# Moving the node-degree, segment-end and row-start preparation for the GAT layers from just after layer 0 to just before the layer-2 edge loop, on the Vector and Tensor engines

A Trainium2 kernel in raw Bass, reviewed for correctness before it was run.

## The reference

~~~python
import numpy as np
import jax
import jax.numpy as jnp
def _softmax(x, axis=-1):
    return jax.nn.softmax(x, axis=axis)
def _gelu(x):
    return jax.nn.gelu(x, approximate=True)
def _silu(x):
    return jax.nn.silu(x)
def _sigmoid(x):
    return jax.nn.sigmoid(x)
def _layernorm(x, axis=-1, eps=1e-05):
    m = jnp.mean(x, axis=axis, keepdims=True)
    v = jnp.var(x, axis=axis, keepdims=True)
    return (x - m) / jnp.sqrt(v + eps)
def _scatter_add(tgt, idx, src, axis=0):
    return tgt.at[idx].add(src)
def _segment_sum(src, seg, n):
    return jax.ops.segment_sum(src, seg, n)
kernel_name = 'mk_gnn_resnorm_d4_gnn_r32_5fd1a9'
def setup_inputs(seed: int=0):
    np.random.seed(seed)
    _w = jnp.asarray
    def _rec_inputs():
        import jax
        import jax.numpy as jnp
        _gk = jax.random.key(seed)
        x = -0.0005121 + 1.001 * jax.random.normal(jax.random.fold_in(_gk, 1), (3125, 64), jnp.float32)
        _s = jax.random.randint(jax.random.fold_in(_gk, 2), (25000,), 0, 3125, jnp.int32)
        _d = jax.random.randint(jax.random.fold_in(_gk, 3), (25000,), 0, 3125, jnp.int32)
        _loop = jnp.arange(3125, dtype=jnp.int32)
        src = jnp.concatenate([_s, _d, _loop])
        dst = jnp.concatenate([_d, _s, _loop])
        _o = jnp.argsort(dst, stable=True)
        src = src[_o]
        dst = dst[_o]
        edge_attr_8 = 0.000398945 + 1.00003 * jax.random.normal(jax.random.fold_in(_gk, 12), (53125, 8), jnp.float32)
        edge_type_16 = jax.random.randint(jax.random.fold_in(_gk, 14), (53125,), 0, 16, jnp.int32)
        edge_type_9 = jax.random.randint(jax.random.fold_in(_gk, 15), (53125,), 0, 9, jnp.int32)
        return (x, src, dst, edge_attr_8, edge_type_16, edge_type_9)
    x, src, dst, edge_attr_8, edge_type_16, edge_type_9 = _rec_inputs()
    def _L0_gnn_setup():
        import jax, jax.numpy as jnp
        import numpy as np
        N_NODES = 50000
        E_EDGES = 25000
        IN_F = 64
        OUT_F = 64
        EDGE_F = 8
        key = jax.random.key(seed)
        ks = jax.random.split(key, 6)
        x = jax.random.normal(ks[0], (N_NODES, IN_F), dtype=jnp.float32)
        edge_index = jax.random.randint(ks[1], (2, E_EDGES), 0, N_NODES, dtype=jnp.int64)
        edge_attr = jax.random.normal(ks[2], (E_EDGES, EDGE_F), dtype=jnp.float32)
        fan_in1 = 2 * IN_F + EDGE_F
        W1 = jax.random.normal(ks[3], (fan_in1, OUT_F), dtype=jnp.float32) / np.sqrt(fan_in1)
        b1 = jnp.zeros((OUT_F,), dtype=jnp.float32)
        W2 = jax.random.normal(ks[4], (OUT_F, OUT_F), dtype=jnp.float32) / np.sqrt(OUT_F)
        b2 = jnp.zeros((OUT_F,), dtype=jnp.float32)
        return {'x': x, 'edge_index': edge_index, 'edge_attr': edge_attr, 'W1': W1, 'b1': b1, 'W2': W2, 'b2': b2}
    _L0_gnn_all = _L0_gnn_setup()
    _L0_gnn_in = {k: v for k, v in _L0_gnn_all.items() if k in ('W1', 'b1', 'W2', 'b2')}
    del _L0_gnn_all
    def _L1_gnn_setup():
        import jax, jax.numpy as jnp
        import numpy as np
        N_NODES = 3125
        HIDDEN = 64
        N_REL = 9
        N_LAYERS = 3
        N_EDGES = 31250
        key = jax.random.key(seed)
        k1, k2, k3, k4, k5 = jax.random.split(key, 5)
        edge_index = jax.random.randint(k1, (2, N_EDGES), 0, N_NODES, dtype=jnp.int64)
        edge_type = jax.random.randint(k2, (N_EDGES,), 0, N_REL, dtype=jnp.int64)
        embeddings = jax.random.uniform(k3, (N_NODES, HIDDEN), dtype=jnp.float32)
        weights = jax.random.uniform(k4, (N_LAYERS, 2 * N_REL, HIDDEN, HIDDEN), dtype=jnp.float32)
        biases = jax.random.uniform(k5, (N_LAYERS, 2 * N_REL, HIDDEN), dtype=jnp.float32)
        return {'edge_index': edge_index, 'edge_type': edge_type, 'embeddings': embeddings, 'weights': weights, 'biases': biases}
    _L1_gnn_all = _L1_gnn_setup()
    _L1_gnn_in = {k: v for k, v in _L1_gnn_all.items() if k in ('weights', 'biases')}
    del _L1_gnn_all
    def _L2_gnn_setup():
        import jax, jax.numpy as jnp
        import numpy as np
        N_NODES = 3125
        N_EDGES = 50000
        IN_FEAT = 64
        OUT_FEAT = 64
        NUM_RELS = 16
        key = jax.random.key(seed)
        k1, k2, k3, k4, k5 = jax.random.split(key, 5)
        feat = jax.random.normal(k1, (N_NODES, IN_FEAT), dtype=jnp.float32)
        weight = jax.random.normal(k2, (NUM_RELS, IN_FEAT, OUT_FEAT), dtype=jnp.float32)
        src = jax.random.randint(k3, (N_EDGES,), 0, N_NODES, dtype=jnp.int32)
        dst = jax.random.randint(k4, (N_EDGES,), 0, N_NODES, dtype=jnp.int32)
        etypes = jax.random.randint(k5, (N_EDGES,), 0, NUM_RELS, dtype=jnp.int32)
        return {'feat': feat, 'weight': weight, 'src': src, 'dst': dst, 'etypes': etypes}
    _L2_gnn_all = _L2_gnn_setup()
    _L2_gnn_in = {k: v for k, v in _L2_gnn_all.items() if k in ('weight',)}
    del _L2_gnn_all
    def _L3_gnn_setup():
        import jax, jax.numpy as jnp
        import numpy as np
        N_NODES = 50000
        N_EDGES = 25000
        D = 64
        NEG_SLOPE = 0.2
        def _gat_conv(x, src, dst, W, a_src, a_dst, b, n_nodes):
            h = x @ W
            alpha_s = h @ a_src
            alpha_d = h @ a_dst
            e = alpha_s[src] + alpha_d[dst]
            e = jnp.where(e > 0, e, NEG_SLOPE * e)
            m = jax.ops.segment_max(e, dst, num_segments=n_nodes)
            m = jnp.where(jnp.isfinite(m), m, 0.0)
            ex = jnp.exp(e - m[dst])
            s = jax.ops.segment_sum(ex, dst, num_segments=n_nodes)
            alpha = ex / (s[dst] + 1e-16)
            out = jax.ops.segment_sum(alpha[:, None] * h[src], dst, num_segments=n_nodes)
            return out + b
        def _add_self_loops(edge_index, n_nodes):
            loop = jnp.arange(n_nodes, dtype=edge_index.dtype)
            src = jnp.concatenate([edge_index[0], loop])
            dst = jnp.concatenate([edge_index[1], loop])
            return (src, dst)
        key = jax.random.key(seed)
        ks = jax.random.split(key, 16)
        x = jax.random.normal(ks[0], (N_NODES, D), dtype=jnp.float32)
        edge_index = jax.random.randint(ks[1], (2, N_EDGES), 0, N_NODES, dtype=jnp.int32)
        sc = 1.0 / np.sqrt(D)
        def lin(k):
            return jax.random.uniform(k, (D, D), jnp.float32, -sc, sc)
        def att(k):
            return jax.random.uniform(k, (D,), jnp.float32, -sc, sc)
        return {'x': x, 'edge_index': edge_index, 'W1': lin(ks[2]), 'a1s': att(ks[3]), 'a1d': att(ks[4]), 'b1': jnp.zeros((D,), jnp.float32), 'W2': lin(ks[5]), 'a2s': att(ks[6]), 'a2d': att(ks[7]), 'b2': jnp.zeros((D,), jnp.float32), 'W3': lin(ks[8]), 'a3s': att(ks[9]), 'a3d': att(ks[10]), 'b3': jnp.zeros((D,), jnp.float32)}
    _L3_gnn_all = _L3_gnn_setup()
    _L3_gnn_in = {k: v for k, v in _L3_gnn_all.items() if k in ('W1', 'a1s', 'a1d', 'b1', 'W2', 'a2s', 'a2d', 'b2', 'W3', 'a3s', 'a3d', 'b3')}
    del _L3_gnn_all
    return {'x': x, 'src': src, 'dst': dst, 'edge_attr_8': edge_attr_8, 'edge_type_16': edge_type_16, 'edge_type_9': edge_type_9, 'L0_gnn_W1': _L0_gnn_in['W1'], 'L0_gnn_b1': _L0_gnn_in['b1'], 'L0_gnn_W2': _L0_gnn_in['W2'], 'L0_gnn_b2': _L0_gnn_in['b2'], 'L1_gnn_weights': _L1_gnn_in['weights'], 'L1_gnn_biases': _L1_gnn_in['biases'], 'L2_gnn_weight': _L2_gnn_in['weight'], 'L3_gnn_W1': _L3_gnn_in['W1'], 'L3_gnn_a1s': _L3_gnn_in['a1s'], 'L3_gnn_a1d': _L3_gnn_in['a1d'], 'L3_gnn_b1': _L3_gnn_in['b1'], 'L3_gnn_W2': _L3_gnn_in['W2'], 'L3_gnn_a2s': _L3_gnn_in['a2s'], 'L3_gnn_a2d': _L3_gnn_in['a2d'], 'L3_gnn_b2': _L3_gnn_in['b2'], 'L3_gnn_W3': _L3_gnn_in['W3'], 'L3_gnn_a3s': _L3_gnn_in['a3s'], 'L3_gnn_a3d': _L3_gnn_in['a3d'], 'L3_gnn_b3': _L3_gnn_in['b3']}
def reference(x, src, dst, edge_attr_8, edge_type_16, edge_type_9, L0_gnn_W1, L0_gnn_b1, L0_gnn_W2, L0_gnn_b2, L1_gnn_weights, L1_gnn_biases, L2_gnn_weight, L3_gnn_W1, L3_gnn_a1s, L3_gnn_a1d, L3_gnn_b1, L3_gnn_W2, L3_gnn_a2s, L3_gnn_a2d, L3_gnn_b2, L3_gnn_W3, L3_gnn_a3s, L3_gnn_a3d, L3_gnn_b3):
    import jax
    import jax.numpy as jnp
    def _L0_gnn_ref(x, edge_index, edge_attr, W1, b1, W2, b2):
        import jax, jax.numpy as jnp
        import numpy as np
        N_NODES = 50000
        E_EDGES = 25000
        IN_F = 64
        OUT_F = 64
        EDGE_F = 8
        src, dst = (edge_index[0], edge_index[1])
        msg_input = jnp.concatenate([x[src], x[dst], edge_attr], axis=1)
        h = jax.nn.relu(msg_input @ W1 + b1)
        msg = h @ W2 + b2
        out = jax.ops.segment_sum(msg, dst, num_segments=x.shape[0])
        return out
    def _L1_gnn_ref(edge_index, edge_type, embeddings, weights, biases):
        import jax, jax.numpy as jnp
        import numpy as np
        N_NODES = 3125
        HIDDEN = 64
        N_REL = 9
        N_LAYERS = 3
        N_EDGES = 31250
        N, E = embeddings.shape
        L = weights.shape[0]
        R = weights.shape[1] // 2
        idx0 = edge_index[0]
        idx1 = edge_index[1]
        rel0 = edge_type
        rel1 = edge_type + R
        output = embeddings
        for l in range(L):
            T = jnp.einsum('ne,reo->rno', embeddings, weights[l])
            m0 = T[rel0, idx0] + biases[l][rel0]
            m1 = T[rel1, idx1] + biases[l][rel1]
            m = jnp.concatenate([m0, m1], axis=0)
            d = jnp.concatenate([idx0, idx1], axis=0)
            s = jax.ops.segment_sum(m, d, num_segments=N)
            cnt = jax.ops.segment_sum(jnp.ones((d.shape[0],), m.dtype), d, num_segments=N)
            hidden = jnp.where(cnt[:, None] > 0, s / jnp.maximum(cnt, 1.0)[:, None], 0.0)
            if l + 1 < L:
                hidden = jax.nn.relu(hidden)
            output = hidden
        return output
    def _L2_gnn_ref(feat, weight, src, dst, etypes):
        import jax, jax.numpy as jnp
        import numpy as np
        N_NODES = 3125
        N_EDGES = 50000
        IN_FEAT = 64
        OUT_FEAT = 64
        NUM_RELS = 16
        n_nodes = feat.shape[0]
        h_rel = jnp.einsum('nf,rfo->rno', feat, weight)
        msg = h_rel[etypes, src]
        out = jax.ops.segment_sum(msg, dst, num_segments=n_nodes)
        return out
    def _L3_gnn_ref(x, edge_index, W1, a1s, a1d, b1, W2, a2s, a2d, b2, W3, a3s, a3d, b3):
        import jax, jax.numpy as jnp
        import numpy as np
        N_NODES = 50000
        N_EDGES = 25000
        D = 64
        NEG_SLOPE = 0.2
        def _gat_conv(x, src, dst, W, a_src, a_dst, b, n_nodes):
            h = x @ W
            alpha_s = h @ a_src
            alpha_d = h @ a_dst
            e = alpha_s[src] + alpha_d[dst]
            e = jnp.where(e > 0, e, NEG_SLOPE * e)
            m = jax.ops.segment_max(e, dst, num_segments=n_nodes)
            m = jnp.where(jnp.isfinite(m), m, 0.0)
            ex = jnp.exp(e - m[dst])
            s = jax.ops.segment_sum(ex, dst, num_segments=n_nodes)
            alpha = ex / (s[dst] + 1e-16)
            out = jax.ops.segment_sum(alpha[:, None] * h[src], dst, num_segments=n_nodes)
            return out + b
        def _add_self_loops(edge_index, n_nodes):
            loop = jnp.arange(n_nodes, dtype=edge_index.dtype)
            src = jnp.concatenate([edge_index[0], loop])
            dst = jnp.concatenate([edge_index[1], loop])
            return (src, dst)
        n = x.shape[0]
        src, dst = _add_self_loops(edge_index, n)
        h = _gat_conv(x, src, dst, W1, a1s, a1d, b1, n)
        h = jax.nn.relu(h)
        h = _gat_conv(h, src, dst, W2, a2s, a2d, b2, n)
        h = jax.nn.relu(h)
        return _gat_conv(h, src, dst, W3, a3s, a3d, b3, n)
    edge_index = jnp.stack([src, dst])
    x = _layernorm(x + _L0_gnn_ref(x, edge_index, edge_attr_8, L0_gnn_W1, L0_gnn_b1, L0_gnn_W2, L0_gnn_b2), axis=-1)
    x = _layernorm(x + _L1_gnn_ref(edge_index, edge_type_9, x, L1_gnn_weights, L1_gnn_biases), axis=-1)
    x = _layernorm(x + _L2_gnn_ref(x, L2_gnn_weight, src, dst, edge_type_16), axis=-1)
    x = _layernorm(x + _L3_gnn_ref(x, edge_index, L3_gnn_W1, L3_gnn_a1s, L3_gnn_a1d, L3_gnn_b1, L3_gnn_W2, L3_gnn_a2s, L3_gnn_a2d, L3_gnn_b2, L3_gnn_W3, L3_gnn_a3s, L3_gnn_a3d, L3_gnn_b3), axis=-1)
    return x
_drawn_inputs = setup_inputs
def setup_inputs(seed=0):
    import zlib
    import numpy as np
    out = dict(_drawn_inputs(seed))
    spreads = {'L0_gnn_b1': (0.0, 0.1),
     'L0_gnn_b2': (0.0, 0.1),
     'L3_gnn_b1': (0.0, 0.53),
     'L3_gnn_b2': (0.0, 0.267),
     'L3_gnn_b3': (0.0, 0.1)}
    factors = {'L3_gnn_a1s': 31.091,
     'L3_gnn_a1d': 200.0,
     'L3_gnn_a2s': 64.0,
     'L3_gnn_a2d': 200.0,
     'L3_gnn_a3s': 171.417,
     'L3_gnn_a3d': 200.0}
    for name, (base, spread) in spreads.items():
        noise = np.random.default_rng([zlib.crc32(name.encode()), seed]).standard_normal(out[name].shape)
        drawn = base * np.exp(spread * noise) if base else spread * noise
        out[name] = jnp.asarray(drawn.astype(out[name].dtype))
    for name, factor in factors.items():
        out[name] = (out[name] * factor).astype(out[name].dtype)
    return out
~~~

## The kernel before

This version passed the check below.

Parts that the change does not touch are left out, as marked.

~~~python
import concourse.bass as bass
from concourse import mybir
from contextlib import ExitStack
N, F, E, NREL, NTYPE = 3125, 64, 53125, 9, 16
P = 128
BLOCKS = -(-N // P)
NP_ = BLOCKS * P
TILES = -(-E // P)
EP = TILES * P
STEPS = TILES + BLOCKS - 1
TROW = TILES // 4
SROW = STEPS // 4
GS = 4
GROUPS = STEPS // GS
RING = 20
START = RING - GROUPS % RING
OUTER = (START + GROUPS) // RING
HOTS = 10
OWN_ROWS = 11
BATCH = 5 * GS
BATCHES = STEPS // BATCH
SPAN = 5 * GS
FRONT = 8 * GS
ACC0 = F + 1 + NREL
GW = F + 1
BIG = 1e30
EPS = 1e-5
def gnn_kernel(nc, x, ints, prev_dst, attr_t, w0_pq, w0_attr, w0_out, w1, w2, w3, w3_t, a3, b3, out):
    fp32, bf16, i32 = mybir.dt.float32, mybir.dt.bfloat16, mybir.dt.int32
    ALU, ACT, AX = mybir.AluOpType, mybir.ActivationFunctionType, mybir.AxisListType
    ds = bass.ds
    src_rows = nc.dram_tensor("src_rows", [NP_, F], fp32).ap()
    rel_rows = nc.dram_tensor("rel_rows", [NP_ * NTYPE, F], fp32).ap()
    gat_rows = [nc.dram_tensor(f"gat_rows{n}", [NP_, F], fp32).ap() for n in range(3)]
    keys = nc.dram_tensor("keys", [STEPS * P + 1, 1], fp32).ap()
    attr_parts = nc.dram_tensor("attr_parts", [3 * 8, EP], bf16).ap()
    sorted_edges = nc.dram_tensor("sorted_edges", [EP, 12], fp32).ap()
    sorted_ints = nc.dram_tensor("sorted_ints", [4, EP], i32).ap()
    sorted_attr = nc.dram_tensor("sorted_attr", [8, EP], fp32).ap()
    seg_max = nc.dram_tensor("seg_max", [STEPS * P + 1, 1], fp32).ap()
    ctx = ExitStack()
    with ctx:
        def sb(name, shape, dt=fp32):
            return ctx.enter_context(nc.sbuf_tensor(name, shape, dt))
        sems = {}
        def S(name):
            if name not in sems:
                sems[name] = ctx.enter_context(nc.semaphore(name))
# ... lines 49 to 105 left out
        X = sb("X", [P, BLOCKS * F])
        xt_area = sb("xt_area", [P, NP_])
        XT = xt_area[0:F + 1, :]
# ... lines 109 to 133 left out
        PS = ctx.enter_context(nc.psum_tensor("PS", [P, 8 * 512], fp32))
# ... lines 135 to 139 left out
        PARTS = 5 * GS * 3 * ACC0 // 2
# ... lines 141 to 185 left out
        ORDER = {"l0": 0, "l2": GROUPS, "gat": 2 * GROUPS}
        XG = [min(4, BLOCKS - 4 * q) for q in range(-(-BLOCKS // 4))]
# ... lines 188 to 212 left out
        def _(sp):
# ... lines 214 to 278 left out
            sp.dma_start(keys[1:STEPS * P + 1, :].rearrange("(q f) o -> q (f o)", q=SROW),
                         scan[:, :]).then_inc(S("keys_out"), 16)
            sp.dma_start(seg_max[STEPS * P:STEPS * P + 1, :], small[0:1, 1:2]).then_inc(S("keys_out"), 16)
            sp.wait_ge(S("keys_out"), 48)
            sp.dma_start(seg_start[:, :], keys[0:STEPS * P, :].rearrange("(q f) o -> q (f o)", q=SROW))\
              .then_inc(S("prev_key"), 16)
            sp.wait_ge(S("attr_out"), 32)
            tile_of = row_values(tile_row, mybir.EngineType.SP, TILES - 1)
# ... lines 287 to 300 left out
            for n in range(3):
# ... lines 302 to 315 left out
                sp.dma_start(seg_max[0:STEPS * P, :].rearrange("(q f) o -> q (f o)", q=SROW),
                             scan[:, :]).then_inc(S("seg_max_out"), 16)
            sp.wait_ge(S("ln_done"), 4)
            full = N // P
# ... lines 320 to 324 left out
        def _(pool):
# ... lines 326 to 342 left out
            pool.memset(ones[:, :], 1.0)
            pool.memset(upper[:, :], 1.0).then_inc(S("filled"), 1)
            pool.wait_ge(S("filled"), 1)
            for m in (ident, ident_bf):
# ... lines 347 to 365 left out
            pool.memset(small[:, 2:3], EPS)
            pool.memset(carry[:, :], -BIG).then_inc(S("presets"), 1)
            def gathers(li, table, freed, before=0, between=None):
                def group(o, k):
                    if not isinstance(o, int) or group_no(o, k) >= RING:
# ... lines 371 to 403 left out
            for h in range(2):
# ... lines 405 to 408 left out
                pool.tensor_tensor(attr_split[:, 2 * w:3 * w], attr_half, attr_split[:, w:2 * w],
                                   ALU.subtract).then_inc(S("attr_split"), 1)
            pool.wait_ge(S("presets"), 1)
            pool.wait_ge(S("steps_ready"), 1)
# ... lines 413 to 434 left out
        def _(act):
            A = nc.scalar
# ... lines 437 to 575 left out
        def _(dve):
            V = nc.vector
# ... lines 578 to 587 left out
            link(V.tensor_tensor(disorder, dst_i, prev_sb, ALU.is_lt))
            V.tensor_reduce(small[0:TROW, 4:5], disorder, axis=AX.X, op=ALU.add).then_inc(S("order_counted"), 1)
            dve.wait_ge(S("order_psum"), 1)
            V.tensor_scalar(unsorted_i, bank(7, 0, 1, 1), 1.0, None, ALU.min).then_inc(S("order_known"), 1)
            dve.wait_ge(S("order_known"), 1)
            with dve.If(in_disorder(mybir.EngineType.DVE) > 0):
# ... lines 594 to 598 left out
                def edge_hots(sort_wait):
                    V.tensor_scalar(lo_hi_i[:, 0:1], record[:, 1:2].bitcast(i32), P - 1, None, ALU.bitwise_and)
                    sort_wait(V.tensor_scalar(lo_hi_i[:, 1:2], record[:, 1:2].bitcast(i32), 7, None,
                                              ALU.arith_shift_right))
                    V.tensor_copy(dst_col, record[:, 1:2].bitcast(i32))
# ... lines 604 to 607 left out
                V.memset(place, 0.0)
                V.tensor_scalar(below, upper[:, :], -1.0, 1.0, ALU.mult, ALU.add).then_inc(S("sort_free"), 1)
                with dve.Fori(1, TILES + 1) as t:
                    n_sort[0] = 0
# ... lines 612 to 655 left out
            V.tensor_tensor(dst_rest, dst_i, dst_hi, ALU.subtract)
            V.tensor_tensor(src_rest, src_i, src_hi_bf, ALU.subtract).then_inc(S("edge_parts"), 1)
            dve.wait_ge(S("prev_block"), 1)
            first, end = small[0:TROW, 12:16], small[0:TROW, 16:20]
# ... lines 660 to 681 left out
            V.tensor_copy(type9[:, :], bank(6, 0, STEPS))
            V.scalar_tensor_tensor(out=rel_idx[:, 0:STEPS], in0=src_idx[:, 0:STEPS], scalar=float(NTYPE),
                                   in1=bank(5, 0, STEPS), op0=ALU.mult, op1=ALU.add)
            link(V.scalar_tensor_tensor(out=node_loc[:, :], in0=blk, scalar=-float(P),
                                        in1=bank(3, 0, STEPS), op0=ALU.mult, op1=ALU.add))
            V.tensor_scalar(node_loc_bf[:, :], node_loc[:, :], -1.0, float(P), ALU.max, ALU.min)
            hi_i, lo_i = itmp[:, 0:STEPS], itmp[:, STEPS:2 * STEPS]
            V.tensor_scalar(hi_i, src_idx[:, 0:STEPS], 7, None, ALU.arith_shift_right)
            V.tensor_scalar(lo_i, src_idx[:, 0:STEPS], P - 1, None, ALU.bitwise_and)
            link(V.tensor_scalar(tmp, node_loc[:, :], 0.0, None, ALU.is_ge))
            link(V.scalar_tensor_tensor(out=vld, in0=node_loc[:, :], scalar=float(P), in1=tmp,
                                        op0=ALU.is_lt, op1=ALU.mult))
            V.tensor_copy(src_hi[:, :], hi_i)
            link(V.tensor_copy(tmp, lo_i))
            V.scalar_tensor_tensor(out=bucket[:, :], in0=src_hi[:, :], scalar=float(NREL),
                                   in1=type9[:, :], op0=ALU.mult, op1=ALU.add)
            link(V.scalar_tensor_tensor(out=tmp, in0=tmp, scalar=1.0, in1=vld, op0=ALU.add, op1=ALU.mult))
            V.tensor_scalar(src_lo[:, :], tmp, -1.0, None, ALU.add)
            V.tensor_copy(sf[:, 3 * STEPS:4 * STEPS], bank(3, 0, STEPS)).then_inc(S("dst_step"), 1)
            dve.wait_ge(S("q_read"), len(XG))
            qv = q_parts.rearrange("p (b a f) -> p b a f", a=3, f=F)
            link(V.tensor_copy(qv[:, :, 0, :], xv(nA[:, :])))
            link(V.tensor_tensor(xv(nB[:, :]), xv(nA[:, :]), qv[:, :, 0, :], ALU.subtract))
            link(V.tensor_copy(qv[:, :, 1, :], xv(nB[:, :])))
            link(V.tensor_tensor(xv(nA[:, :]), xv(nB[:, :]), qv[:, :, 1, :], ALU.subtract))
            V.tensor_copy(qv[:, :, 2, :], xv(nA[:, :])).then_inc(S("q_parts"), 1)
            dve.wait_ge(S("keys_psum"), 1)
            V.tensor_copy(scan[:, :], bank(6, 0, 512, SROW)).then_inc(S("keys_staged"), 1)
            dve.wait_ge(S("w_in"), 16 * 7)
            wp = lambda a: w0_attr_parts[0:24, a * F:(a + 1) * F]
            w_all = w0_attr_sb[0:24, :]
            link(V.tensor_copy(wp(0), w_all))
            link(V.tensor_tensor(w_all, w_all, wp(0), ALU.subtract))
            link(V.tensor_copy(wp(1), w_all))
            V.tensor_tensor(wp(2), w_all, wp(1), ALU.subtract).then_inc(S("w0_attr_ready"), 1)
            link(V.memset(acc[:, :], 0.0))
            def hots(layer, g, k, before=0):
# ... lines 719 to 723 left out
            def rest_of(layer, k, lag, value, before, g, relu=False, w=F):
                dve.wait_ge(S("part0"), ORDER[layer] + before + g + 1)
                if relu:
                    i = V.scalar_tensor_tensor(out=value, in0=value, scalar=0.0, in1=part(k - lag, 0, w),
                                               op0=ALU.max, op1=ALU.subtract)
                else:
                    i = V.tensor_tensor(value, value, part(k - lag, 0, w), ALU.subtract)
                i.then_inc(S("rest"), 1)
            def third_part(layer, k, lag, rest, before, g, w=F):
                dve.wait_ge(S("part1"), ORDER[layer] + before + g + 1)
                V.tensor_tensor(part(k - lag, 2, w), rest, part(k - lag, 1, w), ALU.subtract)\
                    .then_inc(S("parts"), 1)
            first_block = row_values(first_row, mybir.EngineType.DVE, BLOCKS - 1, 1, 8)
# ... lines 737 to 745 left out
            def l0(o, k):
                if live(o, k, 0):
# ... lines 748 to 754 left out
                    for s in range(GS):
                        at = (k % 2 * GS + s) * 226
                        i = V.tensor_scalar(bucket_hot[:, at:at + 226], iota_bf[:, :],
                                            bucket[:, ds(g * GS + s, 1)], None, ALU.is_equal)
                    i.then_inc(S("l0_hots"), 1)
                if live(o, k, 3):
                    kk = (k - 3) % 5
                    rest_of("l0", k, 3, xv(nB[:, kk * 256:kk * 256 + 256]), 0, group_no(o, k) - 3, relu=True)
                if live(o, k, 2):
                    g, kk = group_no(o, k) - 2, k - 2
                    dve.wait_ge(S(f"rows_in{kk % RING}"), rows_in_count(0, o, kk))
                    dve.wait_ge(S("l0_expanded"), g + 1)
                    reached(dve, S("parts"), g - 4)
                    V.tensor_tensor(xv(nB[:, kk % 5 * 256:kk % 5 * 256 + 256]), rows_in_slot(kk),
                                    xv(bank(2 + kk % 2, 0, 256)), ALU.add).then_inc(S("l0_pre"), 1)
                    reached(dve, S("summed"), g - 4)
                    V.tensor_tensor(part(kk, 0)[:, :, F + 1:ACC0],
                                    lane[:, 0:NREL].unsqueeze(1).to_broadcast([P, GS, NREL]),
                                    type9[:, ds(g * GS, GS)].unsqueeze(2).to_broadcast([P, GS, NREL]),
                                    ALU.is_equal)
                if live(o, k, 4):
                    kk = (k - 4) % 5
                    third_part("l0", k, 4, xv(nB[:, kk * 256:kk * 256 + 256]), 0, group_no(o, k) - 4)
                add_sums("l0", o, k, ACC0)
            pipeline(dve, l0, 6)
            dve.wait_ge(S("added"), GROUPS)
            dve.wait_ge(S("src_counts"), 1)
            cv = xv(counts[:, :], 2 * NREL)
            av = xv(acc[:, 0:BLOCKS * ACC0], ACC0)
            V.tensor_copy(cv[:, :, 0:NREL], xv(bank(6, 0, BLOCKS * NREL), NREL))
            link(V.tensor_copy(cv[:, :, NREL:], av[:, :, F + 1:]))
            link(V.tensor_reduce(col(10), cv, axis=AX.X, op=ALU.add))
            link(V.tensor_scalar(col(10), col(10), 1.0, None, ALU.max))
            V.reciprocal(col(11), col(10))
            link(V.tensor_copy(col(12), av[:, :, F]))
            V.tensor_scalar(col(13), col(12), 0.0, None, ALU.is_gt).then_inc(S("degree"), 1)
            dve.wait_ge(S("degree_psum"), 1)
            link(V.tensor_copy(col(14), bank(7, 32, 32 + BLOCKS)))
            link(V.tensor_tensor_scan(col(15), ones[:, 0:BLOCKS],
                                      col(14), 0.0, ALU.mult, ALU.add))
            link(V.tensor_tensor(col(15), col(15), col(14), ALU.subtract))
            link(V.tensor_tensor(col(15), col(15), node_base[:, :], ALU.add))
            link(V.tensor_tensor(col(15), col(15), bank(7, 0, BLOCKS), ALU.add))
            link(V.tensor_scalar(col(15), col(15), -float(STEPS * P), None, ALU.add))
            link(V.tensor_tensor(col(15), col(15), col(13), ALU.mult))
            V.tensor_scalar(end_idx[:, :], col(15), float(STEPS * P), None, ALU.add)
            dve.wait_ge(S("prev_key"), 16)
            link(V.tensor_tensor(seg_start[:, :], scan[:, :], seg_start[:, :], ALU.not_equal))
            link(V.tensor_reduce(tail[:, 0:1], seg_start[:, :], axis=AX.X, op=ALU.max))
            link(V.tensor_scalar(tail[:, 1:2], tail[:, 0:1], -BIG, None, ALU.mult))
            V.tensor_scalar(seg_start[:, :], seg_start[:, :], -BIG, None, ALU.mult)\
                .then_inc(S("row_start_in"), 1)
            dve.wait_ge(S("row_start_psum"), 1)
            link(V.tensor_copy(row_start[:, :], bank(7, 64, 64 + SROW, 1)))
            def layer_norm(n):
                link(V.tensor_reduce(col(0), xv(nA[:, :]), axis=AX.X, op=ALU.add))
                link(V.tensor_scalar(col(0), col(0), 1.0 / F, None, ALU.mult))
                link(V.tensor_tensor(xv(nA[:, :]), xv(nA[:, :]),
                                     col(0).unsqueeze(2).to_broadcast([P, BLOCKS, F]), ALU.subtract))
                link(V.tensor_tensor(nB[:, :], nA[:, :], nA[:, :], ALU.mult))
                V.tensor_reduce(col(1), xv(nB[:, :]), axis=AX.X, op=ALU.add).then_inc(S("ln_var"), 1)
                dve.wait_ge(S("ln_std"), n + 1)
                link(V.reciprocal(col(3), col(2)))
                V.tensor_tensor(xv(X[:, :]), xv(nA[:, :]),
                                col(3).unsqueeze(2).to_broadcast([P, BLOCKS, F]), ALU.mult)\
                    .then_inc(S("ln_done"), 1)
            for q in range(4):
                nb = min(8, BLOCKS - 8 * q)
                dve.wait_ge(S("out0_psum"), q + 1)
                i = V.tensor_tensor(nA[:, q * 512:q * 512 + nb * F], X[:, q * 512:q * 512 + nb * F],
                                    bank(2 + q % 2, 0, nb * F), ALU.add)
                i.then_inc(S("out0_added"), 1)
            dve.wait_ge(S("out0_added"), 4)
            layer_norm(0)
            for b in range(BLOCKS):
                dve.wait_ge(S("rel1_psum"), b + 1)
                z = relprod[:, b % 2 * 1152:(b % 2 + 1) * 1152].rearrange("p (r f) -> p r f", f=F)
                lo = (b % 2) * 3
                V.tensor_tensor(z, PS[:, lo * 512:lo * 512 + 1152].rearrange("p (r f) -> p r f", f=F),
                                cv[:, b, :].unsqueeze(2).to_broadcast([P, 2 * NREL, F]), ALU.mult)\
                    .then_inc(S("rel1_read"), 1)
                dve.wait_ge(S("rel1_read"), b + 1)
                V.tensor_reduce(nA[:, b * F:(b + 1) * F], z.rearrange("p r f -> p f r"),
                                axis=AX.X, op=ALU.add).then_inc(S("rel1_sum"), 1)
            dve.wait_ge(S("rel1_sum"), BLOCKS)
            link(V.tensor_tensor(xv(nA[:, :]), xv(nA[:, :]),
                                 col(11).unsqueeze(2).to_broadcast([P, BLOCKS, F]), ALU.mult))
            link(V.tensor_tensor(nA[:, :], nA[:, :], X[:, :], ALU.add))
            layer_norm(1)
            for b in range(BLOCKS):
                dve.wait_ge(S("rel_psum"), b + 1)
                if b >= 2:
                    dve.wait_ge(S(f"l2_table{b % 2}"), 16 * (b // 2))
                V.tensor_copy(rel_stage[:, (b % 2) * 1024:(b % 2) * 1024 + 512],
                              bank(2 + (b % 2) * 2)).then_inc(S("rel_staged_v"), 1)
            dve.wait_ge(S("rel_staged_v"), BLOCKS)
            V.memset(acc[:, :], 0.0).then_inc(S("arena_free"), 1)
            dve.wait_ge(S("arena_free"), 1)
            def l2(o, k):
                if live(o, k, 0):
                    g = group_no(o, k)
                    hots("l2", g, k)
                    reached(dve, S("l2_srcT_psum"), g - 1)
                    V.tensor_tensor(
                        hot_T[:, k % 2 * 512:k % 2 * 512 + 512].rearrange("p (s c) -> p s c", s=GS),
                        iota_bf[:, 0:P].unsqueeze(1).to_broadcast([P, GS, P]),
                        src_lo[:, ds(g * GS, GS)].unsqueeze(2).to_broadcast([P, GS, P]), ALU.is_equal)\
                        .then_inc(S("l2_hots"), 1)
                if live(o, k, 3):
                    rest_of("l2", k, 3, rows_in_slot(k - 3), 0, group_no(o, k) - 3)
                if live(o, k, 4):
                    third_part("l2", k, 4, rows_in_slot(k - 4), 0, group_no(o, k) - 4)
                add_sums("l2", o, k, F)
            pipeline(dve, l2, 6)
            dve.wait_ge(S("added"), GROUPS + GROUPS)
            link(V.tensor_tensor(nA[:, :], X[:, :], acc[:, 0:BLOCKS * F], ALU.add))
            layer_norm(2)
            def split3(dst, value, rest):
                link(V.tensor_copy(dst(0), value))
                link(V.tensor_tensor(rest, value, dst(0), ALU.subtract))
                link(V.tensor_copy(dst(1), rest))
                link(V.tensor_tensor(rest, rest, dst(1), ALU.subtract))
                return V.tensor_copy(dst(2), rest)
            for n in range(3):
                dve.wait_ge(S("gat_h"), (n + 1) * len(XG))
                hv = xv(node_h[:, :], F + 2)
                V.tensor_copy(col(4), hv[:, :, F])
                link(V.tensor_copy(col(5), hv[:, :, F + 1]))
                split3(lambda a: as_parts[:, a * BLOCKS:(a + 1) * BLOCKS], col(4), col(6))\
                    .then_inc(S("gat_as_parts"), 1)
                def pick(o, before=n * BATCHES):
                    for half in range(2):
# ... lines 887 to 894 left out
                        V.tensor_tensor(pv, pv, bank(4 + half, 0, 500).rearrange("p (s c) -> p s c", c=BLOCKS),
                                        ALU.mult).then_inc(S("gat_p1"), 1)
                        dve.wait_ge(S("gat_p1"), 2 * (before + batch) + 2)
                        V.tensor_reduce(as_edge[:, ds(batch * BATCH, BATCH)], pv, axis=AX.X, op=ALU.add)\
                            .then_inc(S("gat_picked"), 1)
                pick(0)
                with dve.Fori(1, BATCHES // 2) as o:
                    pick(o)
                dve.wait_ge(S("gat_asT_psum"), n + 1)
                V.tensor_tensor_scan(scan[:, :], seg_start[:, :], bank(6, 0, 512, SROW), -BIG,
                                     ALU.add, ALU.max).then_inc(S("gat_scan1"), 1)
                dve.wait_ge(S("gat_tail_psum"), n + 1)
                V.tensor_tensor_scan(carry[:, 1:SROW + 1], row_start[:, :], bank(7, 0, SROW, 1), -BIG,
                                     ALU.add, ALU.max).then_inc(S("gat_carry"), 1)
                dve.wait_ge(S("gat_carry_psum"), n + 1)
                link(V.tensor_copy(carry_col[:, :], bank(7, 128, 129, SROW)))
                V.tensor_tensor_scan(scan[:, :], seg_start[:, :], bank(6, 0, 512, SROW), carry_col[:, 0:1],
                                     ALU.add, ALU.max).then_inc(S("gat_scanned"), 1)
                dve.wait_ge(S("seg_node_in"), 16 * BLOCKS * (n + 1))
                link(V.tensor_tensor(col(6), seg_node[:, :], col(4), ALU.max))
                link(V.tensor_tensor(col(6), col(6), col(5), ALU.add))
                link(V.scalar_tensor_tensor(out=col(6), in0=col(6), scalar=0.2, in1=col(6),
                                            op0=ALU.mult, op1=ALU.max))
                link(V.tensor_tensor(col(7), col(4), col(5), ALU.add))
                link(V.scalar_tensor_tensor(out=col(7), in0=col(7), scalar=0.2, in1=col(7),
                                            op0=ALU.mult, op1=ALU.max))
                V.tensor_tensor(col(7), col(7), col(6), ALU.subtract).then_inc(S("gat_self_e"), 1)
                mv = adm_parts[:, :].rearrange("p (b a c) -> p b a c", a=3, c=2)
                link(split3(lambda a: mv[:, :, a, 0], col(5), col(9)))
# ... lines 924 to 928 left out
                V.tensor_copy(sv[:, :, F], col(8))
                link(V.tensor_tensor(sv[:, :, 0:F], hv[:, :, 0:F], wide(8), ALU.mult))
                def gat(o, k, before=n * GROUPS):
                    if live(o, k, 0):
                        g = group_no(o, k)
                        hots("gat", g, k, before).then_inc(S("gat_hots"), 1)
                    if live(o, k, 2):
# ... lines 936 to 942 left out
                        dve.wait_ge(S("gat_z"), 2 * (before + g) + 1)
                        V.scalar_tensor_tensor(out=z, in0=z, scalar=0.2, in1=z, op0=ALU.mult, op1=ALU.max)\
                            .then_inc(S("gat_z"), 1)
                        dve.wait_ge(S("gat_z"), 2 * (before + g) + 2)
                        V.tensor_tensor(wtmp[:, 16 + kk % 2 * GS:16 + kk % 2 * GS + GS], z, ev[:, :, 1],
                                        ALU.subtract).then_inc(S("gat_logit"), 1)
                    if live(o, k, 3):
                        rest_of("gat", k, 3, scaled_rows(k - 3), before, group_no(o, k) - 3, w=GW)
# ... lines 951 to 954 left out
                dve.wait_ge(S("added"), 2 * GROUPS + (n + 1) * GROUPS)
                link(V.tensor_scalar(col(9), sv[:, :, F], 1e-16, None, ALU.add))
                link(V.reciprocal(col(7), col(9)))
                link(V.tensor_tensor(xv(nB[:, :]), sv[:, :, 0:F], wide(7), ALU.mult))
# ... lines 959 to 968 left out
        def _(pe):
            T = nc.tensor
# ... lines 971 to 1035 left out
            for j in range(4):
                i = T.transpose(bank(6, j * P, (j + 1) * P, SROW),
                                sf[:, 3 * STEPS:4 * STEPS].rearrange("p (q j) -> p j q", j=4)[:, j, :],
                                ident[:, :])
            i.then_inc(S("keys_psum"), 1)
            def sums(layer, o, k, w, values_w, before=0):
# ... lines 1042 to 1073 left out
            pe.wait_ge(S("count_column"), 1)
            T.matmul(bank(6, 0, 226), ident_bf[:, :], zero_bf[:, 0:226], start=True, stop=False,
                     skip_group_check=True)
            def l0(o, k):
                bs = block_of(o, k, 1)
                sums("l0", o, k, ACC0, F)
                if live(o, k, 1):
                    g, kk = group_no(o, k) - 1, k - 1
                    pe.wait_ge(S("l0_hotT"), g + 1)
                    reached(pe, S("l0_pre"), g - 1)
                    pe.wait_ge(S(f"attr_in{kk % 5}"), 64 * (4 * o + kk // 5 - 1))
                    for s in range(GS):
                        ps = bank(2 + kk % 2, s * F, (s + 1) * F)
                        e = (kk % 5 * GS + s) * P
                        for a in range(3):
                            T.matmul(ps, attr_ring[0:24, e:e + P], w0_attr_parts[0:24, a * F:(a + 1) * F],
                                     start=a == 0, stop=False)
                        for a in range(3):
                            i = T.matmul(ps, hot_T[:, (kk % 2 * GS + s) * P:(kk % 2 * GS + s + 1) * P],
                                         q_parts[:, ds(bs[s] * (3 * F) + a * F, F)], start=False, stop=a == 2)
                    i.then_inc(S("l0_expanded"), 1)
                if live(o, k, 0):
                    g = group_no(o, k)
                    pe.wait_ge(S("l0_hots"), g + 1)
                    transpose_hots("l0", k, g)
                    for s in range(GS):
                        i = T.matmul(bank(6, 0, 226), src_hot[:, (k % 2 * GS + s) * P:(k % 2 * GS + s + 1) * P],
                                     bucket_hot[:, (k % 2 * GS + s) * 226:(k % 2 * GS + s + 1) * 226],
                                     start=False, stop=False, skip_group_check=True)
                    i.then_inc(S("l0_counted"), 1)
            pipeline(pe, l0, 5)
            T.matmul(bank(6, 0, 226), ident_bf[:, :], zero_bf[:, 0:226], start=False, stop=True,
                     skip_group_check=True).then_inc(S("src_counts"), 1)
            pe.wait_ge(S("degree"), 1)
            T.matmul(bank(7, 0, BLOCKS), upper[:, :], col(12), start=True, stop=True)
            T.matmul(bank(7, 32, 32 + BLOCKS), ones[:, :], col(12), start=True, stop=True)\
                .then_inc(S("degree_psum"), 1)
            pe.wait_ge(S("row_start_in"), 1)
            T.transpose(bank(7, 64, 64 + SROW, 1), tail[:, 1:2], ident[0:SROW, 0:SROW])\
                .then_inc(S("row_start_psum"), 1)
            for q, nb in enumerate(XG):
                if q >= 2:
                    pe.wait_ge(S("sum_T"), q - 1)
                for s in range(nb):
                    b = 4 * q + s
                    i = T.transpose(bank(q % 2, s * P, (s + 1) * P, F + 1),
                                    acc[:, b * ACC0:b * ACC0 + F + 1], ident[:, :])
                i.then_inc(S("sum_T_psum"), 1)
            for q in range(4):
                nb = min(8, BLOCKS - 8 * q)
                pe.wait_ge(S("sum_T"), min(len(XG), 2 * q + 2))
                if q >= 2:
                    pe.wait_ge(S("out0_added"), q - 1)
                for s in range(nb):
                    b = 8 * q + s
                    i = T.matmul(bank(2 + q % 2, s * F, (s + 1) * F), XT[:, b * P:(b + 1) * P],
                                 w0_out_sb[0:F + 1, :], start=True, stop=True)
                i.then_inc(S("out0_psum"), 1)
            pe.wait_ge(S("ln_done"), 1)
            transpose_X(1, X)
            pe.wait_ge(S("xT"), 2 * len(XG))
            pe.wait_ge(S("row_of_ones"), 2)
            for b in range(BLOCKS):
                if b >= 2:
                    pe.wait_ge(S("rel1_read"), b - 1)
                lo = (b % 2) * 3
                for a in range(0, 2 * NREL * F, 512):
                    w = min(512, 2 * NREL * F - a)
                    i = T.matmul(PS[:, lo * 512 + a:lo * 512 + a + w], XT[:, b * P:(b + 1) * P],
                                 w1_sb[0:F + 1, a:a + w], start=True, stop=True)
                i.then_inc(S("rel1_psum"), 1)
            pe.wait_ge(S("ln_done"), 2)
            transpose_X(2, X)
            pe.wait_ge(S("xT"), 3 * len(XG))
            for b in range(BLOCKS):
                if b >= 2:
                    pe.wait_ge(S("rel_staged_v"), b - 1)
                    pe.wait_ge(S("rel_staged_a"), b - 1)
                for a in range(2):
                    i = T.matmul(bank(2 + (b % 2) * 2 + a), XT[0:F, b * P:(b + 1) * P],
                                 w2_sb[0:F, a * 512:(a + 1) * 512], start=True, stop=True)
                i.then_inc(S("rel_psum"), 1)
            pe.wait_ge(S("arena_free"), 1)
            def l2(o, k):
                sums("l2", o, k, F, F)
                if live(o, k, 0):
                    g = group_no(o, k)
                    pe.wait_ge(S("l2_hots"), g + 1)
                    reached(pe, S("l2_srcT"), g - 1)
                    for s in range(GS):
                        i = T.transpose(bank(k % 2).bitcast(bf16)[:, s * P:(s + 1) * P],
                                        hot_T[:, (k % 2 * GS + s) * P:(k % 2 * GS + s + 1) * P], ident_bf[:, :])
                    i.then_inc(S("l2_srcT_psum"), 1)
            pipeline(pe, l2, 5)
            pe.wait_ge(S("l2_srcT"), GROUPS)
            for n in range(3):
                pe.wait_ge(S("w3_in"), 48 * (n + 1))
                pe.wait_ge(S("ln_done") if n == 0 else S("gat_done"), 3 if n == 0 else n)
                T.matmul(bank(7, 0, 2, F), w3T_sb[:, :], a3_sb[:, :], start=True, stop=True)\
                    .then_inc(S("gat_wa_psum"), 1)
                transpose_X(3 + n, X if n == 0 else nA)
                pe.wait_ge(S("gat_wa"), n + 1)
                for q, nb in enumerate(XG):
                    pe.wait_ge(S("xT"), (3 + n) * len(XG) + q + 1)
                    if q >= 2:
                        pe.wait_ge(S("gat_h"), n * len(XG) + q - 1)
                    for s in range(nb):
                        b = 4 * q + s
                        i = T.matmul(bank(2 + q % 2, s * (F + 2), (s + 1) * (F + 2)),
                                     XT[0:F, b * P:(b + 1) * P], w3_sb[:, :], start=True, stop=True)
                    i.then_inc(S("gat_h_psum"), 1)
                pe.wait_ge(S("gat_h_psum"), (n + 1) * len(XG))
                pe.sem_inc(S("weights_free"), 1)
                pe.wait_ge(S("gat_as_parts"), n + 1)
                def look_up(o, before=n * BATCHES):
                    for half in range(2):
# ... lines 1190 to 1201 left out
                for j in range(4):
                    i = T.transpose(bank(6, j * P, (j + 1) * P, SROW),
                                    as_edge[:, :].rearrange("p (q j) -> p j q", j=4)[:, j, :], ident[:, :])
                i.then_inc(S("gat_asT_psum"), 1)
                pe.wait_ge(S("gat_scan1"), n + 1)
                T.transpose(bank(7, 0, SROW, 1), scan[:, 511:512], ident[0:SROW, 0:SROW])\
                    .then_inc(S("gat_tail_psum"), 1)
                pe.wait_ge(S("gat_carry"), n + 1)
                T.matmul(bank(7, 128, 129, SROW), carry[0:1, 0:SROW], ones[0:1, 0:1], start=True, stop=True)\
                    .then_inc(S("gat_carry_psum"), 1)
                pe.wait_ge(S("gat_adm_parts"), n + 1)
# ... lines 1213 to 1230 left out
_INS = ["x", "ints", "prev_dst", "attr_t", "w0_pq", "w0_attr", "w0_out", "w1", "w2", "w3", "w3_t", "a3", "b3"]
def laid_out(inputs):
# ... lines 1233 to 1236 left out
    return {
        "x": np.concatenate([f("x"), np.zeros((NP_ - N, F), f32)]),
        "ints": np.stack([padded(f("src"), NP_ - 1), padded(f("dst"), NP_ - 1),
                          padded(f("edge_type_16"), 0), padded(f("edge_type_9"), 0)]),
        "prev_dst": np.concatenate([f("dst")[:1], padded(f("dst"), NP_ - 1)[:-1]])[None],
        "attr_t": np.ascontiguousarray(np.concatenate([f("edge_attr_8"), np.zeros((EP - E, 8), f32)]).T),
        "w0_pq": np.concatenate([
            np.concatenate([f("L0_gnn_W1")[0:F], f("L0_gnn_W1")[F:2 * F]], axis=1),
            np.concatenate([np.zeros(F, f32), f("L0_gnn_b1")])[None]]),
        "w0_attr": np.ascontiguousarray(f("L0_gnn_W1")[2 * F:]),
        "w0_out": np.concatenate([f("L0_gnn_W2"), f("L0_gnn_b2")[None]]),
        "w1": np.concatenate([f("L1_gnn_weights").transpose(0, 2, 1, 3).reshape(3, F, 2 * NREL * F),
                              f("L1_gnn_biases").reshape(3, 1, 2 * NREL * F)], axis=1),
        "w2": np.ascontiguousarray(f("L2_gnn_weight").transpose(1, 0, 2).reshape(F, NTYPE * F)),
        "w3": np.stack([f(f"L3_gnn_W{n}") for n in (1, 2, 3)]),
        "w3_t": np.ascontiguousarray(np.stack([f(f"L3_gnn_W{n}").T for n in (1, 2, 3)])),
        "a3": np.ascontiguousarray(np.stack([np.stack([f(f"L3_gnn_a{n}s"), f(f"L3_gnn_a{n}d")], axis=1)
                                             for n in (1, 2, 3)])),
        "b3": np.stack([f(f"L3_gnn_b{n}")[None] for n in (1, 2, 3)]),
    }
def kernel(**inputs):
# ... lines 1258 to 1261 left out
    args = [nc.dram_tensor(f"in_{n}", arrays[n].shape, mybir.dt.from_np(arrays[n].dtype),
                           kind="ExternalInput").ap() for n in _INS]
    out = nc.dram_tensor("out", (N, F), mybir.dt.float32, kind="ExternalOutput").ap()
# ... lines 1265 to 1268 left out
~~~

## The change

The block that derives `end_idx`, `seg_start`, `tail` and `row_start` is needed only by the three GAT layers, yet it sat on the critical path between the layer-0 edge loop and its output projection. The change moves it, with the PE matmuls and the transpose it exchanges with, to the point where the layer-2 relation table has been built. Layer 0's output projection and layer norm can then start sooner, and the handshakes run while the last relation tables are being staged and stored. The arithmetic and the semaphore targets are unchanged.

~~~diff
--- before.py
+++ after.py
@@ -786,27 +786,8 @@
             link(V.tensor_reduce(col(10), cv, axis=AX.X, op=ALU.add))
             link(V.tensor_scalar(col(10), col(10), 1.0, None, ALU.max))
             V.reciprocal(col(11), col(10))
             link(V.tensor_copy(col(12), av[:, :, F]))
-            V.tensor_scalar(col(13), col(12), 0.0, None, ALU.is_gt).then_inc(S("degree"), 1)
-            dve.wait_ge(S("degree_psum"), 1)
-            link(V.tensor_copy(col(14), bank(7, 32, 32 + BLOCKS)))
-            link(V.tensor_tensor_scan(col(15), ones[:, 0:BLOCKS],
-                                      col(14), 0.0, ALU.mult, ALU.add))
-            link(V.tensor_tensor(col(15), col(15), col(14), ALU.subtract))
-            link(V.tensor_tensor(col(15), col(15), node_base[:, :], ALU.add))
-            link(V.tensor_tensor(col(15), col(15), bank(7, 0, BLOCKS), ALU.add))
-            link(V.tensor_scalar(col(15), col(15), -float(STEPS * P), None, ALU.add))
-            link(V.tensor_tensor(col(15), col(15), col(13), ALU.mult))
-            V.tensor_scalar(end_idx[:, :], col(15), float(STEPS * P), None, ALU.add)
-            dve.wait_ge(S("prev_key"), 16)
-            link(V.tensor_tensor(seg_start[:, :], scan[:, :], seg_start[:, :], ALU.not_equal))
-            link(V.tensor_reduce(tail[:, 0:1], seg_start[:, :], axis=AX.X, op=ALU.max))
-            link(V.tensor_scalar(tail[:, 1:2], tail[:, 0:1], -BIG, None, ALU.mult))
-            V.tensor_scalar(seg_start[:, :], seg_start[:, :], -BIG, None, ALU.mult)\
-                .then_inc(S("row_start_in"), 1)
-            dve.wait_ge(S("row_start_psum"), 1)
-            link(V.tensor_copy(row_start[:, :], bank(7, 64, 64 + SROW, 1)))
             def layer_norm(n):
                 link(V.tensor_reduce(col(0), xv(nA[:, :]), axis=AX.X, op=ALU.add))
                 link(V.tensor_scalar(col(0), col(0), 1.0 / F, None, ALU.mult))
                 link(V.tensor_tensor(xv(nA[:, :]), xv(nA[:, :]),
@@ -846,8 +827,27 @@
                 if b >= 2:
                     dve.wait_ge(S(f"l2_table{b % 2}"), 16 * (b // 2))
                 V.tensor_copy(rel_stage[:, (b % 2) * 1024:(b % 2) * 1024 + 512],
                               bank(2 + (b % 2) * 2)).then_inc(S("rel_staged_v"), 1)
+            V.tensor_scalar(col(13), col(12), 0.0, None, ALU.is_gt).then_inc(S("degree"), 1)
+            dve.wait_ge(S("degree_psum"), 1)
+            link(V.tensor_copy(col(14), bank(7, 32, 32 + BLOCKS)))
+            link(V.tensor_tensor_scan(col(15), ones[:, 0:BLOCKS],
+                                      col(14), 0.0, ALU.mult, ALU.add))
+            link(V.tensor_tensor(col(15), col(15), col(14), ALU.subtract))
+            link(V.tensor_tensor(col(15), col(15), node_base[:, :], ALU.add))
+            link(V.tensor_tensor(col(15), col(15), bank(7, 0, BLOCKS), ALU.add))
+            link(V.tensor_scalar(col(15), col(15), -float(STEPS * P), None, ALU.add))
+            link(V.tensor_tensor(col(15), col(15), col(13), ALU.mult))
+            V.tensor_scalar(end_idx[:, :], col(15), float(STEPS * P), None, ALU.add)
+            dve.wait_ge(S("prev_key"), 16)
+            link(V.tensor_tensor(seg_start[:, :], scan[:, :], seg_start[:, :], ALU.not_equal))
+            link(V.tensor_reduce(tail[:, 0:1], seg_start[:, :], axis=AX.X, op=ALU.max))
+            link(V.tensor_scalar(tail[:, 1:2], tail[:, 0:1], -BIG, None, ALU.mult))
+            V.tensor_scalar(seg_start[:, :], seg_start[:, :], -BIG, None, ALU.mult)\
+                .then_inc(S("row_start_in"), 1)
+            dve.wait_ge(S("row_start_psum"), 1)
+            link(V.tensor_copy(row_start[:, :], bank(7, 64, 64 + SROW, 1)))
             dve.wait_ge(S("rel_staged_v"), BLOCKS)
             V.memset(acc[:, :], 0.0).then_inc(S("arena_free"), 1)
             dve.wait_ge(S("arena_free"), 1)
             def l2(o, k):
@@ -1103,15 +1103,8 @@
                     i.then_inc(S("l0_counted"), 1)
             pipeline(pe, l0, 5)
             T.matmul(bank(6, 0, 226), ident_bf[:, :], zero_bf[:, 0:226], start=False, stop=True,
                      skip_group_check=True).then_inc(S("src_counts"), 1)
-            pe.wait_ge(S("degree"), 1)
-            T.matmul(bank(7, 0, BLOCKS), upper[:, :], col(12), start=True, stop=True)
-            T.matmul(bank(7, 32, 32 + BLOCKS), ones[:, :], col(12), start=True, stop=True)\
-                .then_inc(S("degree_psum"), 1)
-            pe.wait_ge(S("row_start_in"), 1)
-            T.transpose(bank(7, 64, 64 + SROW, 1), tail[:, 1:2], ident[0:SROW, 0:SROW])\
-                .then_inc(S("row_start_psum"), 1)
             for q, nb in enumerate(XG):
                 if q >= 2:
                     pe.wait_ge(S("sum_T"), q - 1)
                 for s in range(nb):
@@ -1152,8 +1145,15 @@
                 for a in range(2):
                     i = T.matmul(bank(2 + (b % 2) * 2 + a), XT[0:F, b * P:(b + 1) * P],
                                  w2_sb[0:F, a * 512:(a + 1) * 512], start=True, stop=True)
                 i.then_inc(S("rel_psum"), 1)
+            pe.wait_ge(S("degree"), 1)
+            T.matmul(bank(7, 0, BLOCKS), upper[:, :], col(12), start=True, stop=True)
+            T.matmul(bank(7, 32, 32 + BLOCKS), ones[:, :], col(12), start=True, stop=True)\
+                .then_inc(S("degree_psum"), 1)
+            pe.wait_ge(S("row_start_in"), 1)
+            T.transpose(bank(7, 64, 64 + SROW, 1), tail[:, 1:2], ident[0:SROW, 0:SROW])\
+                .then_inc(S("row_start_psum"), 1)
             pe.wait_ge(S("arena_free"), 1)
             def l2(o, k):
                 sums("l2", o, k, F, F)
                 if live(o, k, 0):
~~~

## The check

The check is the build for the chip, then a run in the instruction-level simulator with its race detector on. The run must end, and the outputs must be finite and agree with the reference within bounds. The ways it can end:

A. it passes
B. a data race: two accesses to the same memory (SBUF, PSUM or DRAM) that nothing orders, a PSUM bank conflict among them
C. a semaphore race: a wait that different increments can meet, or an increment or clear that is not ordered with a wait and can change what the wait sees
D. deadlock or hang: instructions wait on each other for ever, whether the build finds the cycle, the simulator stops, or the run times out
E. NaN or inf turns up in an output or on the way
F. wrong values: finite, but they differ from the reference by more than the check allows
G. a read of memory that was never written or still holds another tile's data, or an access out of bounds
H. the build refuses the kernel: no space, an operand or instruction that the hardware rules do not allow, or a check of the builder such as low-precision accumulation
I. the chip stops the program with an error

## The review, before the run

**Least trusted: PE's first reads of `acc` after layer 0.** `acc` is accumulated by DVE in `add_sums("l0", o, k, ACC0)`, which signals `added`. PE then reads it in `T.transpose(bank(q % 2, ...), acc[:, b * ACC0:b * ACC0 + F + 1], ident[:, :])`.

Before the change, `pe.wait_ge(S("degree"), 1)` stood between PE's layer-0 pipeline and these transposes. DVE increments `degree` only after `dve.wait_ge(S("added"), GROUPS)`, so the wait also meant that `acc` was complete. Both `degree` and `row_start_in` are now awaited after the relation-table loop.

What PE now does after `pipeline(pe, l0, 5)`:
- The `src_counts` matmul waits for nothing.
- For q = 0 and 1 the transposes wait for nothing.
- For q = 2 to 6 they wait for `sum_T` ≥ q − 1. No DVE line in this region increments `sum_T`; it appears to be the evacuation of PE's own transposes.
- The first later PE wait visibly met by DVE is `out0_added`, after all seven transpose batches have been issued.

In numbers, TILES = 416, STEPS = 440 and GROUPS = 110. -style figures aside, PE's pipeline has depth 5 and DVE's has depth 6, and DVE adds a group's sums after PE produces them. Waits inside `sums` for bank reuse can cover earlier groups. They cannot cover the add of group 109, which needs PE's own last sums first.

Destinations are sorted and padded with `NP_ - 1`, so the last steps add into block 24. PE reads block 24 in batch q = 6. Only the speed of the intervening copies separates DVE's write from PE's read, and no semaphore does. Even if timing keeps the value right, happens-before is missing. An early PE would read a partial sum.

An indirect order through the hidden `sum_T` code would require that engine to wait, directly or through another engine, for DVE's final `added` or a later DVE increment. Nothing shown suggests it.

**Handshake and deadlock.** DVE finishes 25 `rel_psum` trips, then increments `degree`. PE finishes the same 25 trips, then waits for it. `degree_psum`, `row_start_in`, `row_start_psum` and `arena_free` follow in matching order on both engines. The last `rel_staged_a` is not needed for this exchange. No cycle is visible, unless a hidden engine needs `degree` before layer 1.

**Bank 7.** The layer-1 products use columns 0–1151 and 1536–2687, which are banks 0–2 and 3–5. The relation tables use banks 2–5. Bank 7 is therefore free at the new place. DVE reads `row_start` from it before the increment of `arena_free`, and PE waits for that before layer 2. The two degree matmuls are single groups in disjoint columns.

**Banks 2 and 3 at out0.** DVE's `l0_pre` reads feed the parts that PE's final sums need, so these reads are already ordered.

**Bank 6.** DVE reads the counts after `src_counts`. No intervening visible write was found.

**Small columns.** `layer_norm` uses columns 0–3. Columns 10 and 11 hold the layer-1 counts and their reciprocal. Column 12 survives to the new place. `cv` and `col(12)` are copied out of `acc` well before the layer-2 memset.

**`end_idx`, `seg_start`, `row_start`.** These are still written before the GAT layers on DVE, and the `link` calls keep the chain ordered. The `prev_key` wait still precedes the overwrite of `seg_start`.

**`scan`.** It must keep the keys through layer 1. The visible code does not write it there. Hidden aliasing with an arena is a smaller doubt.

**Semaphores.** No increment count or target changed, and each handshake is still used once.

**Numerics, shapes and build.** The instructions and operands are the same, so no new refusal is expected. The GAT arithmetic is unchanged if its buffers are intact.

Chances: A 7%, B 83%, C 1%, D 3%, E 1%, F 4%, G 1%, H 0%, I 0%.

Forecast: B.

## The result

The version failed with a data race.

~~~text
RaceCondition: Single-core race (core 0)
READ(acc) without proper synchronization with prior op WRITE(acc) which is DVE instruction #1259, but this READ is only synchronized with DVE instructions through #1257.
Prior Instruction I-11436 : DVE TensorTensor out=[dt.float32@acc_set:R[DVE_tmp_11441][[2072, 128], [1, 296]]] in=[dt.float32@acc_set:R[DVE_tmp_11441][[2072, 128], [1, 296]], dt.float32@PS_set+2560:[[4096, 128], [1, 296]]] op=AluOpType.add  update:S[added]++1
Current Instruction I-22474 :  PE Matmult wait:S[sum_T]>=5 out=[dt.float32@PS_set:[[4096, 65], [1, 128]]] in=[dt.float32@ident_set:[[128, 128], [1, 128]], dt.float32@acc_set+1776:[[2072, 128], [1, 65]]] start_tensor_calc=True stop_tensor_calc=True is_transpose=True tile_size=(128, 128) tile_position=(0, 0)  update:S[sum_T_psum]++1
~~~

## The repair

A later version passed the same check. Against the failing version:

~~~diff
--- before.py
+++ after.py
@@ -1098,18 +1098,19 @@
                     transpose_hots("l0", k, g)
                     for s in range(GS):
                         i = T.matmul(bank(6, 0, 226), src_hot[:, (k % 2 * GS + s) * P:(k % 2 * GS + s + 1) * P],
                                      bucket_hot[:, (k % 2 * GS + s) * 226:(k % 2 * GS + s + 1) * 226],
                                      start=False, stop=False, skip_group_check=True)
                     i.then_inc(S("l0_counted"), 1)
             pipeline(pe, l0, 5)
             T.matmul(bank(6, 0, 226), ident_bf[:, :], zero_bf[:, 0:226], start=False, stop=True,
                      skip_group_check=True).then_inc(S("src_counts"), 1)
+            pe.wait_ge(S("added"), GROUPS)
             for q, nb in enumerate(XG):
                 if q >= 2:
                     pe.wait_ge(S("sum_T"), q - 1)
                 for s in range(nb):
                     b = 4 * q + s
                     i = T.transpose(bank(q % 2, s * P, (s + 1) * P, F + 1),
                                     acc[:, b * ACC0:b * ACC0 + F + 1], ident[:, :])
                 i.then_inc(S("sum_T_psum"), 1)
             for q in range(4):
~~~

## Why

The fault is an ordering edge lost with the move. In the version before, PE ran `pe.wait_ge(S("degree"), 1)` between its layer-0 pipeline and the transposes that read `acc`. DVE increments `degree` only after `dve.wait_ge(S("added"), GROUPS)`, and each in-place add into `acc` increments `added`. So that wait served two purposes. It fed the degree matmuls, and it was also what told PE that `acc` was complete.

The change moved the wait, the matmuls and the transpose below the relation-table loop. After `pipeline(pe, l0, 5)` PE now runs the `src_counts` matmul, which waits for nothing. It then goes straight to `T.transpose(bank(q % 2, s * P, (s + 1) * P, F + 1), acc[:, b * ACC0:b * ACC0 + F + 1], ident[:, :])`. The only wait left in that loop is on `sum_T`.

The tool's message fits this in numbers:
- **The read.** It starts at `acc_set+1776` and is 65 wide. With ACC0 = 64 + 1 + 9 = 74, 1776 / 74 = 24, so b = 24. That block is the only one in batch q = 6, since 25 = 6 × 4 + 1. Its wait is `sum_T` ≥ q − 1 = 5, as printed.
- **The write.** It is a DVE add in place, 296 = 4 × 74 columns wide, taking PSUM from element 2560 = 5 × 512 and incrementing `added`. Four neighbouring blocks are updated at an offset held in a register.
- **The gap.** The add is DVE instruction #1259, and the read is ordered only after DVE instructions through #1257. PE's waits in the pipeline and on `sum_T` together fall short of the add. This also settles that `sum_T` carries no hidden dependence on it.

Destinations are sorted and padded with `NP_ - 1` = 3199, which lies in block 24. The last adds therefore touch the block that PE reads last. The six earlier batches were not the reads named.

The repair is one line, `pe.wait_ge(S("added"), GROUPS)`, placed before the transpose loop. GROUPS = 440 / 4 = 110. DVE's own code waits for the same 110 before it leaves layer 0, so the semaphore reaches that count when the layer-0 adds are done. Layer 2 cannot supply any of those 110, because its adds come later on DVE. The increment sits on the add itself, so the wait orders the completed write before the read.

This cures the race and does not merely silence the check. It restores the order of the layer-0 adds before PE's reads of `acc` that `degree` used to give, without bringing back the degree and row-start handshakes. The moved blocks stay where the change put them, and nothing else in the repair differs. The later version's pass shows that those moves needed no further ordering for this check.

The evidence does not settle what value the offset register held. Nor does it show whether the simulated values of the failing version were wrong, since the run stopped at the race.

## On a chip

It could do harm on a chip: the Trainium skill's "Trainium Architecture — The Big Picture" says engines run independently and synchronise only through semaphores, and that unsynchronised access to the same memory is a real hazard. By the code, PE could transpose block 24 before the add lands, so that some of the last 53 nodes (3125 − 24 × 128) could get a partial layer-0 sum. No run on a chip is shown, and the copies behind `sum_T` may often leave DVE enough time.

## The review in hindsight

The review was right, and in the right place. The deciding step was asking what else `pe.wait_ge(S("degree"), 1)` ordered: it traced `degree` back to `dve.wait_ge(S("added"), GROUPS)` and found that PE's reads of `acc` now had no such edge.

It then predicted that block 24 in batch q = 6 would meet the last adds, and the printed read, with offset 1776 and `sum_T` ≥ 5, is exactly that one. It left open an indirect order through the code behind `sum_T`. The message closed that doubt by showing the read two DVE instructions short of the write despite that wait. No real flaw appears in the argument.

## What to carry to other kernels

When a handshake is moved later on one engine, list everything the old wait ordered, including the other buffers that later instructions read, and not only the data that the handshake carries. For each such read, find the wait that still covers the last write, counted to the final trip of the loop. If none is left, wait directly on the semaphore that the writing instruction itself increments, with the full count, as `added` ≥ GROUPS does here.
